# A change to a kernel

A Trainium2 kernel in raw Bass. Each change is traced through the code before it is run; then its result is given, and at the end why.

## The inputs

From the reference program:

~~~python
kernel_name = 'mk_decoder_preln_d1_seqx_r2_a2bd81'
~~~

The reference program's inputs, by name, type and shape:

~~~text
x: float32 [16, 512, 1024]
fside_S2_0: float32 [512]
ctx_2048: float32 [16, 512, 1024]
L0_attn_Wq: float32 [1024, 1024]
L0_attn_Wk: float32 [256, 1024]
L0_attn_Wv: float32 [256, 1024]
L0_attn_memory: float32 [256, 256]
L0_attn_memory_norm: float32 [256, 1]
L0_attn_memory_weight: float32 [1]
L0_xattn_k: float32 [64, 1024]
L0_ffn_weight: float32 [1024, 1024]
L0_ffn_weight_scale: float32 []
L0_ffn_bias: float32 [1024]
~~~

## The kernel

This version passes the check below. Parts that the changes do not touch are left out, as marked.

~~~python
import concourse.bass as bass
from concourse import mybir
from contextlib import ExitStack
P = 128
F32 = mybir.dt.float32
F16 = mybir.dt.float16
U32 = mybir.dt.uint32
ALU = mybir.AluOpType
ACT = mybir.ActivationFunctionType
AX_X = mybir.AxisListType.X
B, S, D = 16, 512, 1024
NQ, NH, DH = 4, 8, 32
DKV = NH * DH
E_ALL = D + 2 * DKV
ND = D // P
NS = S // P
NG = NQ * NH // 4
HX = 8
NHC = S // HX
LN_EPS = 1e-5
TOE_PARTS = 2 * NG
# ... lines 22 to 40 left out
class Count:
    def __init__(self, base=0):
        self.base, self.n = base, 0
    def next(self):
        v = self.base + self.n
        self.n += 1
        return v
# ... lines 48 to 79 stand in the diff
            return ctx.enter_context(nc.sbuf_tensor(name, shape, dt))
        def sem(name):
            return ctx.enter_context(nc.semaphore(name))
        ident = sb("a_ident", [P, P])
        w_hi = sb("a_w_hi", [P, ND, E_ALL], F16)
        w_lo = sb("a_w_lo", [P, ND, E_ALL], F16)
        xin = sb("a_xin", [P, NS, D])
        xres = sb("a_xres", [P, NS, D])
        xT_hi = sb("a_xT_hi", [P, ND, S], F16)
        xT_lo = sb("a_xT_lo", [P, ND, S], F16)
        qk_hi = sb("a_qk_hi", [P, 4, S], F16)
        qk_lo = sb("a_qk_lo", [P, 4, S], F16)
        qs = sb("a_qs", [P, NQ * NH, S], F16)
        ks = sb("a_ks", [P, NH, S], F16)
        v = sb("a_v", [P, NS, DKV])
        probs = sb("a_probs", [P, 2, 4, S])
        sumT = sb("a_sumT", [P, S])
        oT = sb("a_oT", [P, S])
        rsum = sb("a_rsum", [P, 2, 4 * NS])
        mixed = sb("a_mixed", [P, S])
        sq = sb("a_sq", [P, 4, S])
        eq = sb("a_eq", [P, 2, S])
        rq = sb("a_rq", [P, 2, S])
        mem = sb("a_mem", [P, 2, DKV + 1])
        ones = sb("a_ones", [P, DH])
        maxima = sb("a_max", [P, 2, 4, NS])
        mrow = sb("a_mrow", [16, 2, P], F16)
        stats = sb("a_stats", [P, NS, 2, 6])
        mv = sb("a_mv", [P, NS, 2])
        veps = sb("a_veps", [P, NS])
        rstd = sb("a_rstd", [P, NS])
        cell = sb("a_cell", [P, 1])
        mhalf = sb("a_mhalf", [P, NS])
        mixw = sb("a_mixw", [P, 8])
        den = sb("a_den", [P, 2, 2])
# ... lines 115 to 121 left out
        xres_in = sem("a_xres_in")
        x1_out = sem("a_x1_out")
        ready = sem("a_ready")
        filled = sem("a_filled")
        freed = sem("a_freed")
        pr_filled = sem("a_pr_filled")
        pr_freed = sem("a_pr_freed")
# ... lines 129 to 135 stand in the diff
        av_tick = sem("a_av_tick")
        av_done = sem("a_av_done")
        oT_done = sem("a_oT_done")
        mixed_done = sem("a_mixed_done")
        stats_done = sem("a_stats_done")
        rstd_done = sem("a_rstd_done")
        norm_done = sem("a_norm_done")
        dve_step = sem("a_dve_step")
        mix1 = sem("a_mix1")
        w_filled = sem("a_w_filled")
        w_hi_done = sem("a_w_hi_done")
        elu_step = sem("a_elu_step")
        bn_step = sem("a_bn_step")
        aggr_step = sem("a_aggr_step")
# ... lines 150 to 155 stand in the diff
        block = ctx.enter_context(nc.Block())
        def w_rows(n):
            if n < ND:
                return Wq[n * P:(n + 1) * P, :]
# ... lines 160 to 165 stand in the diff
            sp.dma_start(mixw[:, 0:1], memory_weight.rearrange("(a n) -> a n", a=1).to_broadcast([P, 1])).then_inc(const_in, 16)
            for c in range(2):
                sp.dma_start(mem[:, c, 0:DKV], memory[c * P:(c + 1) * P, :]).then_inc(const_in, 16)
                sp.dma_start(mem[:, c, DKV:DKV + 1], memory_norm[c * P:(c + 1) * P, :]).then_inc(const_in, 16)
            sp.dma_start(xin[:, :, :], x[0].rearrange("(t p) d -> p t d", p=P)).then_inc(xin_in, 16)
            for n in range(N_W):
                wait(sp, w_done, 2 * (n - 3))
                sp.dma_start(xres[:, n % 4, :], w_rows(n)).then_inc(w_in[n % 4], 16)
            sp.wait_ge(w_done, 2 * N_W)
            def batch(b, has_prev, has_next):
                if has_next:
# ... lines 177 to 203 stand in the diff
            nc.gpsimd.memset(ones[:, :], 1.0).then_inc(ready, 1)
            nc.gpsimd.memset(mhalf[:, :], -0.5).then_inc(ready, 1)
            pool.wait_ge(ready, 2)
            nc.gpsimd.memset(ks[3 * DH:3 * DH + 1, :, :], QK_S * QK_S).then_inc(ready, 1)
            pool.wait_ge(ready, 3)
# ... lines 209 to 212 left out
            def batch(b, has_prev, has_next):
                for t in range(8):
                    n = b * 8 + t
                    pool.wait_ge(elu_step, n + 1)
                    if t >= 4:
                        pool.wait_ge(filled, b * FILLS + ND + AT[f"am{t // 2 - 2}"])
                    elif has_prev:
                        pool.wait_ge(filled, b * FILLS + ND - (FILLS - AT[f"am{t // 2 + 2}"]))
                    nc.gpsimd.tensor_tensor(sq[:, t % 4, :], eq[:, t % 2, :], rq[:, t % 2, :], ALU.add).then_inc(sq_done, 1)
                if has_next:
                    norm_scale(b + 1)
            loop_first_last(pool, nb, 1, batch)
        @block.tensor
        def _(pe):
            pe.wait_ge(const_in, 16 * 6)
            pe.wait_ge(ready, 3)
            for n in range(N_W):
                pe.wait_ge(w_in[n % 4], 16 * (n // 4 + 1))
                for c in range(2):
                    wait(pe, w_done, 2 * n + c - 1)
                    for k in range(4):
                        m = nc.tensor.transpose(misc[c][:, k * P:(k + 1) * P], xres[:, n % 4, (4 * c + k) * P:(4 * c + k + 1) * P], ident[:, :])
                    m.then_inc(w_filled, 1)
            pe.wait_ge(w_done, 2 * N_W)
            def fill(f):
                n = f.next()
                wait(pe, freed, n - 1)
                return misc[(f.n - 1) % 2]
            def xn_transposes(f, kk):
                bank = fill(f)
                for st in range(NS):
                    m = nc.tensor.transpose(bank[:, st * P:(st + 1) * P], xin[:, st, kk * P:(kk + 1) * P], ident[:, :])
                m.then_inc(filled, 1)
            def three(out, lhs_hi, lhs_lo, rhs_hi, rhs_lo, first, last):
                nc.tensor.matmul(out, lhs_hi, rhs_hi, start=first, stop=False)
                nc.tensor.matmul(out, lhs_hi, rhs_lo, start=False, stop=False)
                return nc.tensor.matmul(out, lhs_lo, rhs_hi, start=False, stop=last)
            f0 = Count()
            pe.wait_ge(norm_done, NS)
            for kk in range(ND):
                xn_transposes(f0, kk)
            def batch(b, has_prev, has_next):
# ... lines 255 to 286 stand in the diff
                    return score[(tile.n - 1) % 2][:, 0, :]
# ... lines 288 to 294 stand in the diff
                            st = 2 * int(stage[1]) + s
                            for kk in range(ND):
                                if kk % 4 == 0:
                                    score_max(chunk // 4, chunk % 4, 2 * s + kk // 4)
                                m = three(bank[:, s * DKV:(s + 1) * DKV], xT_hi[:, kk, st * P:(st + 1) * P], xT_lo[:, kk, st * P:(st + 1) * P],
                                          w_hi[:, kk, D + DKV:E_ALL], w_lo[:, kk, D + DKV:E_ALL], kk == 0, kk == ND - 1)
                        m.then_inc(pr_filled, 1)
                    else:
                        e0 = (D if stage[0] == "k" else 0) + int(stage[1]) * P
                        bank = proj_bank()
                        for kk in range(ND):
                            if chunk is not None and kk % 2 == 0:
                                score_max(chunk // 4, chunk % 4, kk // 2)
# ... lines 308 to 314 stand in the diff
                    if (g, t, pair) == (0, 0, 0):
                        pe.wait_ge(pr_freed, (b + 1) * 12)
                    if t == 0 and pair == 0:
                        pe.wait_ge(ms_in[g % 2], 16 * (b * 4 + g // 2 + 1))
                    for i in range(2):
                        j = 2 * pair + i
                        m = nc.tensor.matmul(score[pair][:, i, :], ks[0:3 * DH + 1, (g % 2) * 4 + j, t * P:(t + 1) * P],
                                             qs[0:3 * DH + 1, 4 * g + j, :], start=True, stop=True)
                    m.then_inc(s2_filled, 1)
                def weighted(g, t):
                    tick = g * 4 + t
                    pe.wait_ge(exp_done, b * 64 + 2 * tick + 2)
                    if t == 0:
                        wait(pe, oT_done, 2 * (b * NG + g))
                    for j in range(4):
                        rows = slice(DH * j, DH * j + DH)
                        head = (g % 2) * 4 + j
                        nc.tensor.matmul(ps_av[rows, :], v[:, t, head * DH:(head + 1) * DH], probs[:, tick % 2, j, :], start=(t == 0), stop=(t == 3))
                def summed(g, t):
                    tick = g * 4 + t
                    for j in range(4):
# ... lines 336 to 351 stand in the diff
                        last = (g, t - 1) if t else (g - 1, 3)
                        if t == 1 and g + 1 < NG:
                            max_rows(g + 1)
                        scores(g, t, 0)
                        if more:
# ... lines 357 to 362 stand in the diff
                        if more:
                            score_max(g + 2, t, 2)
                        if last[0] >= 0:
                            summed(*last)
                        if more:
                            score_max(g + 2, t, 3)
                        if has_next and (g, t) in XT_AT:
                            kk = XT_AT[g, t]
                            if kk == 0:
# ... lines 372 to 385 stand in the diff
            act.wait_ge(const_in, 16 * 6)
            nc.scalar.activation(mixw[:, 1:2], mixw[:, 0:1], ACT.Exp, scale=-1.0).then_inc(mix1, 1)
            for n in range(2 * N_W):
                act.wait_ge(w_filled, n + 1)
                dst = w_hi[:, 4 * (n % 2):4 * (n % 2) + 4, (n // 2) * P:(n // 2 + 1) * P]
                nc.scalar.activation(dst, misc[n % 2][:, :].rearrange("p (k e) -> p k e", k=4), ACT.Copy, scale=W_S).then_inc(w_hi_done, 1)
            def xn_hi(n_fill, slot, kk):
                act.wait_ge(filled, n_fill + 1)
                nc.scalar.activation(xT_hi[:, kk, :], misc[slot][:, :], ACT.Copy, scale=XN_S).then_inc(hi_done, 1)
            for kk in range(ND):
                xn_hi(kk, kk % 2, kk)
            def batch(b, has_prev, has_next):
                f = Count(b * FILLS + ND)
                for stage in PROJ:
                    f.n += 4 * (s1_chunk(stage) is not None)
                    if stage[0] in "kq":
                        tile = int(stage[1]) + (2 if stage[0] == "q" else 0)
# ... lines 403 to 411 stand in the diff
                            wait(act, sq_done, b * 8 + t - 1)
                            nc.scalar.activation(eq[:, t % 2, :], bank, ACT.Exp, scale=1.0 / (XN_S * W_S))
# ... lines 414 to 420 stand in the diff
                        act.wait_ge(filled, out_end)
                    elif has_prev:
                        act.wait_ge(filled, b * FILLS + ND)
                    nc.scalar.activation(oT[:, :], ps_av[:, :], ACT.Copy).then_inc(oT_done, 1)
                    nc.scalar.activation(sumT[:, :], ps_sum[:, :], ACT.Copy).then_inc(oT_done, 1)
                for g in range(NG):
                    for t in range(NS):
                        tick = g * 4 + t
                        for pair in range(2):
                            n = b * 64 + 2 * tick + pair
                            act.wait_ge(s2_filled, n + 1)
                            if pair == 0:
                                if tick >= 2:
                                    back = tick - 2
                                    if back % 4 == 3:
                                        act.wait_ge(av_done, b * NG + back // 4 + 1)
                                    else:
                                        act.wait_ge(av_tick, b * NG * 3 + (back // 4) * 3 + back % 4 + 1)
                                elif has_prev:
                                    act.wait_ge(av_done, b * NG)
                            nc.scalar.activation(probs[:, tick % 2, 2 * pair:2 * pair + 2, :], score[pair][:, :, :], ACT.Exp,
                                                 scale=DH ** -0.5 / (QK_S * QK_S)).then_inc(exp_done, 1)
                        if t == 1 and g + 1 < NG:
# ... lines 444 to 449 stand in the diff
                            n = f.next()
                            xn_hi(n, (f.n - 1) % 2, XT_AT[g, t])
                        if t == 2 and g > 0:
# ... lines 453 to 463 stand in the diff
            dve.wait_ge(mix1, 1)
            nc.vector.tensor_scalar(mixw[:, 2:3], mixw[:, 1:2], 1.0, None, ALU.add).then_inc(dve_step, 1)
            dve.wait_ge(dve_step, 1)
            nc.vector.reciprocal(mixw[:, 3:4], mixw[:, 2:3]).then_inc(dve_step, 1)
            dve.wait_ge(dve_step, 2)
            nc.vector.tensor_scalar(mixw[:, 4:5], mixw[:, 3:4], -1.0, 1.0, ALU.mult, ALU.add).then_inc(dve_step, 1)
            dve.wait_ge(dve_step, 3)
            for n in range(2 * N_W):
                dve.wait_ge(w_hi_done, n + 1)
                rows = (slice(None), slice(4 * (n % 2), 4 * (n % 2) + 4), slice((n // 2) * P, (n // 2 + 1) * P))
                nc.vector.scalar_tensor_tensor(out=w_lo[rows], in0=misc[n % 2][:, :].rearrange("p (k e) -> p k e", k=4), scalar=W_S,
                                               in1=w_hi[rows], op0=ALU.mult, op1=ALU.subtract).then_inc(w_done, 1)
            def bn(n, st):
                if st == 0:
                    dve.wait_ge(xin_in, 16 * (n + 1))
                for h in range(2):
                    nc.vector.bn_stats(out=stats[:, st, h, :], in_=xin[:, st, h * 512:(h + 1) * 512]).then_inc(bn_step, 1)
                wait_on_cell(nc, cell[:, :], dve, bn_step, n * 2 * NS + 2 * st + 2)
                nc.vector.bn_aggr(out=mv[:, st, :], in_=stats[:, st, :, :]).then_inc(aggr_step, 1)
                if st == NS - 1:
                    dve.wait_ge(aggr_step, n * NS + NS)
                    nc.vector.tensor_scalar(veps[:, :], mv[:, :, 1], LN_EPS, None, ALU.add).then_inc(stats_done, 1)
            def normalise(n, st):
                dve.wait_ge(rstd_done, n + 1)
                nc.vector.tensor_scalar(xin[:, st, :], xin[:, st, :], mv[:, st, 0:1], rstd[:, st:st + 1], ALU.subtract, ALU.mult).then_inc(norm_done, 1)
            def xn_lo(n_fill, n_hi, slot, kk):
                dve.wait_ge(hi_done, n_hi + 1)
                nc.vector.scalar_tensor_tensor(out=xT_lo[:, kk, :], in0=misc[slot][:, :], scalar=XN_S, in1=xT_hi[:, kk, :],
                                               op0=ALU.mult, op1=ALU.subtract).then_inc(freed, 1)
            for st in range(NS):
                bn(0, st)
            for st in range(NS):
                normalise(0, st)
            for kk in range(ND):
                xn_lo(kk, kk, kk % 2, kk)
# ... lines 499 to 523 stand in the diff
                        dve.wait_ge(ms_in[g % 2], 16 * (b * 4 + g // 2))
# ... lines 525 to 547 stand in the diff
                        dve.wait_ge(hi_done, his.next() + 1)
                        if stage[0] == "q":
                            dve.wait_ge(eq_done, b * 8 + tile - 1)
                        nc.vector.scalar_tensor_tensor(out=qk_lo[:, tile % 4, :], in0=bank, scalar=QK_S / (XN_S * W_S),
                                                       in1=qk_hi[:, tile % 4, :], op0=ALU.mult, op1=ALU.subtract).then_inc(pr_freed, 1)
                        if stage[0] == "q":
                            e = eq[:, tile % 2, :]
                            nc.vector.tensor_scalar(e, e, 1.0, 0.0, ALU.subtract, ALU.min).then_inc(elu_step, 1)
                    elif stage[0] == "v":
                        i = int(stage[1])
# ... lines 558 to 574 stand in the diff
                            normalise(b + 1, t)
                        if has_next and (g, t) in XT_AT:
# ... lines 577 to 586 stand in the diff
        nc.sbuf_tensor("f_k", [NHC, P + D], F32) as kf,
        nc.sbuf_tensor("f_hi", [NHC, P + D], F16) as k_hi,
        nc.sbuf_tensor("f_lo", [NHC, P + D], F16) as k_lo,
        nc.semaphore("f_zero") as zeroed,
        nc.semaphore("f_in") as k_in,
        nc.semaphore("f_split") as split,
        nc.semaphore("f_out") as k_out,
        nc.Block() as block,
    ):
        @block.vector
        def _(dve):
# ... lines 598 to 600 left out
            nc.vector.tensor_scalar(k_hi[:, :], kf[:, :], T_S, None, ALU.mult).then_inc(split, 1)
            dve.wait_ge(split, 1)
            nc.vector.scalar_tensor_tensor(out=k_lo[:, :], in0=kf[:, :], scalar=T_S, in1=k_hi[:, :],
                                           op0=ALU.mult, op1=ALU.subtract).then_inc(split, 1)
# ... lines 605 to 611 left out
def copy_toeplitz(sp, k_pad, toeplitz, toe_done, part):
    h0 = part * NHC // TOE_PARTS
    for half in range(2):
        rows = k_pad[half, h0, P:]
        shifted = bass.AP(rows.tensor, rows.offset, [[P + D, NHC // TOE_PARTS], [-1, P], [1, D]])
        sp.dma_start(toeplitz[h0:h0 + NHC // TOE_PARTS, :, half, :], shifted).then_inc(toe_done, 16)
def conv_phase(nc, x1, ctx_in, toeplitz, toe_done, skip, ident_in, x2, absmax, moments, nh):
    NL = D // P
    NP = HX * P
    with ExitStack() as ctx:
        def sb(name, shape, dt=F32):
            return ctx.enter_context(nc.sbuf_tensor(name, shape, dt))
        def sem(name):
            return ctx.enter_context(nc.semaphore(name))
        ident = sb("c_ident", [P, P])
        xh = sb("c_xh", [P, 2, D])
        ch = sb("c_ch", [P, 2, D])
        xres = sb("c_xres", [P, 2, D])
# ... lines 630 to 642 left out
        oT = sb("c_oT", [P, 2, NL, P])
# ... lines 644 to 686 left out
        def _(sp):
            sp.dma_start(ident[:, :], ident_in).then_inc(const_in, 16)
# ... lines 689 to 698 left out
            def channel(h, pair, q, has_prev, has_next, ahead):
                if has_next:
                    if has_prev:
                        sp.wait_ge(y_done, h * NL)
                    load_filter(h + 1, 1 - q)
                if ahead:
                    sp.wait_ge(res_done, h + 1)
                    if not has_prev:
                        sp.wait_ge(tr_filled, 4)
                    load_rows(h + 2, q)
                if has_prev:
                    sp.wait_ge(bk_read, 2 * h)
                    sp.dma_start(x2[h - 1], xres[:, 1 - q, :]).then_inc(x2_out[1 - q], 16)
            channel_loop(sp, nh, channel)
            sp.wait_ge(bk_read, 2 * nh)
            sp.dma_start(x2[nh - 1], xres[:, (nh - 1) % 2, :]).then_inc(x2_out[(nh - 1) % 2], 16)
# ... lines 715 to 717 left out
        def _(pool):
            nc.gpsimd.memset(mhalf[:, :], -0.5).then_inc(ready, 1)
            pool.wait_ge(const_in, 32)
            nc.gpsimd.tensor_scalar(skp[:, :, :], skp[:, :, :], T_S, None, ALU.mult).then_inc(skp_done, 1)
            pool.wait_ge(ready, 1)
            pool.wait_ge(skp_done, 1)
            def skip_share(h, q):
                pool.wait_ge(tr_read, 4 * (h + 1))
                n = Count(h * 6)
                nc.gpsimd.tensor_tensor(st1[:, :, :], vT[:, :, :], gT[:, q, :, :], ALU.mult).then_inc(skip_step, 1)
                pool.wait_ge(skip_step, n.next() + 1)
                s = st1[:, :, :].rearrange("p c (b i) -> p (c b) i", i=HX)
                w = skp[:, h, :].unsqueeze(1).to_broadcast([P, P, HX])
                nc.gpsimd.tensor_tensor(s, s, w, ALU.mult).then_inc(skip_step, 1)
                for width in (4, 2, 1):
                    pool.wait_ge(skip_step, n.next() + 1)
                    nc.gpsimd.tensor_tensor(s[:, :, 0:width], s[:, :, 0:width], s[:, :, width:2 * width], ALU.add).then_inc(skip_step, 1)
                pool.wait_ge(skip_step, n.next() + 1)
                nc.gpsimd.tensor_tensor(sterm[:, q, :, :].rearrange("p c (b j) -> p (c b) j", j=HX),
                                        uT[:, q, :, :].rearrange("p c (b j) -> p (c b) j", j=HX),
                                        s[:, :, 0:1].to_broadcast([P, P, HX]), ALU.mult).then_inc(skip_step, 1)
                n.next()
# ... lines 740 to 745 left out
            def sum_block(h, q, a):
                n = Count(h * NL * 3 + a * 3)
# ... lines 748 to 750 left out
                nc.gpsimd.tensor_tensor(tr[:, 0:512], zz[:, 0:512], zz[:, 512:1024], ALU.add).then_inc(tree_step, 1)
                pool.wait_ge(tree_step, n.next() + 1)
                nc.gpsimd.tensor_tensor(tr[:, 0:256], tr[:, 0:256], tr[:, 256:512], ALU.add).then_inc(tree_step, 1)
                pool.wait_ge(tree_step, n.next() + 1)
                nc.gpsimd.tensor_tensor(tr[:, 0:128], tr[:, 0:128], tr[:, 128:256], ALU.add).then_inc(tree_step, 1)
                pool.wait_ge(tree_step, n.next() + 1)
                nc.gpsimd.tensor_tensor(oT[:, q, a, :], tr[:, 0:128], sterm[:, q, a, :], ALU.add).then_inc(o_done, 1)
# ... lines 758 to 760 left out
            def channel(h, pair, q, has_prev, has_next, ahead):
                for a in range(NL):
                    if a == 2 and has_next:
                        skip_share(h + 1, 1 - q)
                    if a == 3 and has_prev:
# ... lines 766 to 772 left out
        def _(pe):
            pe.wait_ge(const_in, 32)
            def forward(h, q):
                pe.wait_ge(vh_done, h + 1)
                for src in range(2):
                    if src:
                        pe.wait_ge(c_in[q], pair_count(h, q))
                    for c in range(2):
                        wait(pe, tr_read, 4 * h + 2 * src + c - 1)
                        for k in range(4):
                            cols = slice((4 * c + k) * P, (4 * c + k + 1) * P)
                            m = nc.tensor.transpose(bankT[c][:, k * P:(k + 1) * P], vh[:, cols] if src == 0 else ch[:, q, cols], ident[:, :])
                        m.then_inc(tr_filled, 1)
            def backward(h, q):
                for c in range(2):
                    pe.wait_ge(o_done, h * NL + 4 * c + 4)
                    wait(pe, bk_read, 2 * h + c - 1)
                    for k in range(4):
                        m = nc.tensor.transpose(bankT[2 + c][:, k * P:(k + 1) * P], oT[:, q, 4 * c + k, :], ident[:, :])
                    m.then_inc(bk_filled, 1)
            def conv(h, q, a):
                wait(pe, z_done, h * NL + a - 1)
                for c in range(a + 1):
# ... lines 796 to 799 left out
                    for wt, src, first, last in ((wt_hi, u_hi, True, False), (wt_hi, u_lo, False, False), (wt_lo, u_hi, False, True)):
                        for n in range(2):
                            m = nc.tensor.matmul(y[a % 2][:, n, :], wt, src[:, q, c, n * 512:(n + 1) * 512],
                                                 start=(first and c == 0), stop=(last and c == a))
# ... lines 804 to 816 left out
        def _(act):
# ... lines 818 to 832 left out
            def residual(h, q):
# ... lines 834 to 836 left out
                nc.scalar.activation(xres[:, q, :], xh[:, q, :], ACT.Copy).then_inc(res_done, 1)
# ... lines 838 to 854 left out
        def _(dve):
            def normalise(h, q):
# ... lines 857 to 862 left out
                nc.vector.tensor_scalar(veps[:, 0:1], mv[:, 1:2], LN_EPS, None, ALU.add).then_inc(veps_done, 1)
            def normalise_end(h, q):
                dve.wait_ge(rstd_done, h + 1)
                wait(dve, tr_filled, 4 * h - 2)
                nc.vector.tensor_scalar(vh[:, :], xh[:, q, :], mv[:, 0:1], rstd[:, :], ALU.subtract, ALU.mult).then_inc(vh_done, 1)
# ... lines 868 to 879 left out
            def gate(h, q, a):
                dve.wait_ge(y_done, h * NL + a + 1)
                wait(dve, tree_step, 3 * (h * NL + a - 1) - 2)
                nc.vector.tensor_tensor(z[:, a % 2, :].rearrange("p (i b j) -> p i b j", i=HX, j=HX),
                                        y[a % 2][:, :, :].rearrange("p n (i b j) -> p (n i) b j", i=HX // 2, j=HX),
                                        gT[:, q, a, :].rearrange("p (b i) -> p i b", i=HX).unsqueeze(3).to_broadcast([P, HX, B, HX]),
                                        ALU.mult).then_inc(z_done, 1)
            def add_result(h, q):
                dve.wait_ge(res_done, h + 1)
                for c in range(2):
                    dve.wait_ge(bk_filled, 2 * h + c + 1)
                    part = xres[:, q, c * 512:(c + 1) * 512]
                    nc.vector.tensor_tensor(part, part, bankT[2 + c][:, :], ALU.add).then_inc(bk_read, 1)
                for c in range(2):
                    dve.wait_ge(bk_read, 2 * h + c + 1)
                    nc.vector.bn_stats(out=stats2[:, c, :], in_=xres[:, q, c * 512:(c + 1) * 512]).then_inc(bn2_step, 1)
# ... lines 896 to 898 left out
                nc.vector.tensor_scalar(veps[:, 1:2], mv2[:, 1:2], LN_EPS, None, ALU.add).then_inc(veps2_done, 1)
            def largest(h, q):
                dve.wait_ge(rstd2_done, h + 1)
                nc.vector.tensor_scalar(zn[:, :], xres[:, q, :], mv2[:, 0:1], mv2[:, 1:2], ALU.subtract, ALU.mult).then_inc(zn_done, 1)
# ... lines 903 to 948 left out
def ffn_phase(nc, x2, weight, weight_scale, bias, ident_in, absmax, moments, out, nt):
    NT3 = 3
    with ExitStack() as ctx:
        def sb(name, shape, dt=F32):
            return ctx.enter_context(nc.sbuf_tensor(name, shape, dt))
        def sem(name):
            return ctx.enter_context(nc.semaphore(name))
        ident = sb("g_ident", [P, P])
# ... lines 957 to 974 left out
        bank = [ctx.enter_context(nc.psum_tensor(f"g_b{i}", [P, 512], F32)) for i in range(2)]
# ... lines 976 to 999 left out
        rows_out = out.rearrange("b (h i) d -> h b i d", i=HX)
        @block.sync
        def _(sp):
            sp.dma_start(ident[:, :], ident_in).then_inc(const_in, 16)
# ... lines 1004 to 1010 left out
            def tile(n, quad, r):
# ... lines 1012 to 1016 left out
                sp.dma_start(rows_out[n], res[:, r % 2, :]).then_inc(stored[r % 2], 16)
# ... lines 1018 to 1021 left out
        def _(pool):
            nc.gpsimd.memset(ones[:, :], 1.0).then_inc(ones_done, 1)
            pool.wait_ge(const_in, 48)
            def tile(n, quad, r):
                pool.wait_ge(x_in[r], 16 * (quad + 1))
                wait(pool, res_done, n - 1)
                nc.gpsimd.tensor_tensor(xb[:, r % 2, :], xt[:, r, :], bias_all[:, :], ALU.add).then_inc(xb_done, 1)
            quad_loop(pool, nt, tile)
        @block.tensor
        def _(pe):
# ... lines 1032 to 1039 left out
            pe.wait_ge(w_done, 2 * ND)
            pe.wait_ge(top_step, 1)
            nc.tensor.matmul(bank[0][0:1, 0:P], top[:, :], ident[:, :], start=True, stop=True).then_inc(top_T, 1)
# ... lines 1043 to 1066 left out
        def _(act):
            act.wait_ge(const_in, 48)
            nc.scalar.activation(wscale[:, 1:2], wscale[:, 0:1], ACT.Copy, scale=W_S).then_inc(ws_done, 1)
            nc.scalar.activation(ident16[:, :], ident[:, :], ACT.Copy).then_inc(id16_done, 1)
            act.wait_ge(ws_done, 1)
            for n in range(2 * ND):
                act.wait_ge(w_filled, n + 1)
                dst = w_hi[:, 4 * (n % 2):4 * (n % 2) + 4, (n // 2) * P:(n // 2 + 1) * P]
                nc.scalar.activation(dst, bank[n % 2][:, :].rearrange("p (k e) -> p k e", k=4), ACT.Copy, scale=wscale[:, 1:2]).then_inc(w_hi_done, 1)
# ... lines 1076 to 1081 left out
        def _(dve):
            for n in range(2 * ND):
                dve.wait_ge(w_hi_done, n + 1)
                part = (slice(None), slice(4 * (n % 2), 4 * (n % 2) + 4), slice((n // 2) * P, (n // 2 + 1) * P))
                nc.vector.scalar_tensor_tensor(out=w_lo[part], in0=bank[n % 2][:, :].rearrange("p (k e) -> p k e", k=4), scalar=wscale[:, 1:2],
                                               in1=w_hi[part], op0=ALU.mult, op1=ALU.subtract).then_inc(w_done, 1)
            nc.vector.reduce_max(top[:, :], absmax[:, 0:nt], AX_X).then_inc(top_step, 1)
            dve.wait_ge(top_T, 1)
            nc.vector.reduce_max(row[:, P:P + 1], bank[0][0:1, 0:P], AX_X).then_inc(top_step, 1)
            dve.wait_ge(top_step, 2)
            nc.vector.tensor_scalar(row[:, P + 1:P + 2], row[:, P:P + 1], 1.0 / 448.0, 1e-7, ALU.mult, ALU.max).then_inc(top_step, 1)
            dve.wait_ge(top_step, 3)
            nc.vector.reciprocal(row[:, P + 2:P + 3], row[:, P + 1:P + 2]).then_inc(top_step, 1)
# ... lines 1095 to 1097 left out
            nc.vector.tensor_scalar(gain[:, 0:nt], moments[:, 0:nt, 1], inv[:, :], None, ALU.mult).then_inc(top_step, 1)
            dve.wait_ge(top_step, 6)
            def quantise(n, quad, r):
                dve.wait_ge(x_in[r], 16 * (quad + 1))
                s = Count(n * 3)
                nc.vector.tensor_scalar(zt[:, r % 2, :], xt[:, r, :], moments[:, n, 0:1], gain[:, bass.ds(n, 1)], ALU.subtract, ALU.mult).then_inc(z_step, 1)
                dve.wait_ge(z_step, s.next() + 1)
                nc.vector.tensor_scalar(power[:, r % 2, :].bitcast(U32), zt[:, r % 2, :].bitcast(U32), 0x7F800000, None, ALU.bitwise_and).then_inc(z_step, 1)
                dve.wait_ge(z_step, s.next() + 1)
                nc.vector.tensor_scalar(power[:, r % 2, :], power[:, r % 2, :], 2.0 ** -6, 1.5 * 2.0 ** 20, ALU.max, ALU.mult).then_inc(z_step, 1)
                dve.wait_ge(z_step, s.next() + 1)
                nc.vector.tensor_tensor(zt[:, r % 2, :], zt[:, r % 2, :], power[:, r % 2, :], ALU.add).then_inc(sum_step, 1)
# ... lines 1110 to 1114 left out
            def tile(n, quad, r):
# ... lines 1116 to 1120 left out
                nc.vector.scalar_tensor_tensor(out=res[:, r % 2, :], in0=acc[r % 2][:, :, :].rearrange("p a n -> p (a n)"), scalar=1.0 / W_S,
                                               in1=xb[:, r % 2, :], op0=ALU.mult, op1=ALU.add).then_inc(res_done, 1)
# ... lines 1123 to 1134 left out
def decoder_layer(nc, x, skip, context, Wq, Wk, Wv, memory, memory_norm, memory_weight, k, weight, weight_scale, bias, ident, out):
    x1 = nc.dram_tensor("x1_rows", [B, S, D], F32).ap()
    x2 = nc.dram_tensor("x2_rows", [NHC, P, D], F32).ap()
    k_pad = nc.dram_tensor("filter_halves", [2, NHC, P + D], F16).ap()
# ... lines 1139 to 1150 left out
def kernel(**inputs):
# ... lines 1152 to 1162 left out
    ident = np.eye(P, dtype=np.float32)
# ... lines 1164 to 1169 left out
~~~

## The check

Each version is built for the chip and then run in the instruction-level simulator with its race detector on. The run must end, and the outputs must be finite and agree with the reference within bounds. A version can fail by a data race, a semaphore race, a deadlock, NaN or inf, wrong values, a read of memory that it has not written, or a refusal by the build. The simulator fills memory that was never written with NaN and refuses most reads of bytes that still belong to an earlier tile.

## Change 1, to the kernel above

~~~diff
--- before.py
+++ after.py
@@ -48,32 +48,30 @@
     def now(self):
         return self.base + self.n
 def s1_chunk(stage):
-    order = ["q2", "q3", "q4", "q5", "q6", "q7", "v0", "v1"]
+    order = ["q4", "q5", "am1", "q6", "q7", "am2", "v0", "v1"]
     return order.index(stage) if stage in order else None
-PROJ = ["k0", "k1", "q0", "q1", "q2", "q3", "am0", "q4", "q5", "am1", "q6", "q7", "am2", "v0", "v1"]
+PROJ = ["k0", "k1", "q0", "q1", "q2", "q3", "am0", "q4", "q5", "am1", "q6", "q7", "rows0", "am2", "v0", "v1"]
 def fill_plan(has_next):
     n, at = 0, {}
     for stage in PROJ:
-        n += 4 * (stage[:2] == "am")
+        n += 4 * (stage[:2] == "am") + 4 * (s1_chunk(stage) is not None) + (stage == "rows0")
         at[stage] = n
-        n += 4 * (s1_chunk(stage) is not None)
-    n += 1
-    at["rows", 0] = n
+    at["rows", 0] = at["rows0"]
     for g in range(NG):
         for t in range(NS):
             if t == 1 and g + 1 < NG:
                 n += 1
                 at["rows", g + 1] = n
             n += 4 * (g + 2 < NG)
+            n += g == NG - 1
+            at["am3"] = n
             if has_next and (g, t) in XT_AT:
                 n += 1
                 at["xt"] = n
             n += 2 * (t == 2 and g > 0)
-    n += 4
-    at["am3"] = n
     at["all"] = n + 2
     return at
-XT_AT = {(2, 1): 0, (3, 1): 1, (4, 1): 2, (5, 1): 3, (6, 1): 4, (6, 3): 5, (7, 1): 6, (7, 3): 7}
+XT_AT = {(2, 1): 0, (3, 1): 1, (4, 1): 2, (5, 1): 3, (5, 3): 4, (6, 1): 5, (6, 3): 6, (7, 1): 7}
 def attention_phase(nc, x, Wq, Wk, Wv, memory, memory_norm, memory_weight, ident_in, k_pad, toeplitz, toe_done, x1, nb):
     with ExitStack() as ctx:
         def sb(name, shape, dt=F32):
@@ -129,7 +127,7 @@
         hi_done = sem("a_hi_done")
         eq_done = sem("a_eq_done")
         sq_done = sem("a_sq_done")
-        stacked = [sem(f"a_stacked{i}") for i in range(4)]
+        stacked = [sem(f"a_stacked{i}") for i in range(2)]
         ms_in = [sem(f"a_ms_in{i}") for i in range(2)]
         s2_filled = sem("a_s2_filled")
         exp_done = sem("a_exp_done")
@@ -150,6 +148,7 @@
         mem_step = sem("a_mem_step")
         quot_step = sem("a_quot_step")
         AT = fill_plan(True)
+        assert AT["all"] % 2 == 0 and ND % 2 == 0
         FILLS = AT["all"]
         HIS = 2 + 8 + 8
         N_W = E_ALL // P
@@ -160,6 +159,8 @@
             if n < ND + 2:
                 return Wk[(n - ND) * P:(n - ND + 1) * P, :]
             return Wv[(n - ND - 2) * P:(n - ND - 1) * P, :]
+        def stack_count(b, n):
+            return 16 * 12 * (b * [3, 2][n % 2] + n // 2 + 1)
         @block.sync
         def _(sp):
             sp.dma_start(ident[:, :], ident_in).then_inc(const_in, 16)
@@ -177,27 +178,32 @@
                     sp.wait_ge(filled, b * FILLS + ND - (FILLS - AT["xt"]) if has_prev else ND)
                     sp.dma_start(xin[:, :, :], x[b + 1].rearrange("(t p) d -> p t d", p=P)).then_inc(xin_in, 16)
                 if has_prev:
-                    sp.wait_ge(x1_out, 16 * b)
-                sp.dma_start(xres[:, :, :], x[b].rearrange("(t p) d -> p t d", p=P)).then_inc(xres_in, 16)
-                for n in range(10):
-                    sp.wait_ge(pr_freed, b * 12 + n + 1)
+                    store(b - 1, b * NG)
+                for n in range(5):
+                    sp.wait_ge(pr_freed, b * 12 + 2 * n + 2)
                     for j in range(4):
-                        rows = slice(DH * j, DH * j + DH)
-                        hi, lo = qk_hi[rows, n % 4, :], qk_lo[rows, n % 4, :]
-                        if n < 2:
-                            dst, mid, last = ks[:, 4 * n + j, :], hi, lo
+                        rows, slots = slice(DH * j, DH * j + DH), slice(2 * (n % 2), 2 * (n % 2) + 2)
+                        hi, lo = qk_hi[rows, slots, :], qk_lo[rows, slots, :]
+                        if n == 0:
+                            dst, mid, last = ks[:, j:j + 5:4, :], hi, lo
                         else:
-                            dst, mid, last = qs[:, 4 * (n - 2) + j, :], lo, hi
+                            dst, mid, last = qs[:, 8 * (n - 1) + j:8 * (n - 1) + j + 5:4, :], lo, hi
                         for at, half in ((0, hi), (DH, mid), (2 * DH, last)):
-                            sp.dma_start(dst[at:at + DH], half).then_inc(stacked[n % 4], 16)
+                            sp.dma_start(dst[at:at + DH], half).then_inc(stacked[n % 2], 16)
+                    if n == 1:
+                        if has_prev:
+                            sp.wait_ge(x1_out, 16 * b)
+                        sp.dma_start(xres[:, :, :], x[b].rearrange("(t p) d -> p t d", p=P)).then_inc(xres_in, 16)
                 for g in range(NG):
                     sp.wait_ge(freed, b * FILLS + ND + fill_plan(has_next)["rows", g])
                     sp.dma_start(qs[3 * DH:3 * DH + 1, 4 * g:4 * g + 4, :], mrow[:, g % 2, :]).then_inc(ms_in[g % 2], 16)
                     if not (has_prev and has_next):
                         copy_toeplitz(sp, k_pad, toeplitz, toe_done, g + (NG if has_prev else 0))
-                sp.wait_ge(mixed_done, (b + 1) * NG)
+            def store(b, mixes):
+                sp.wait_ge(mixed_done, mixes)
                 sp.dma_start(x1[b].rearrange("(t p) d -> p t d", p=P), xres[:, :, :]).then_inc(x1_out, 16)
             loop_first_last(sp, nb, 1, batch)
+            store(nb - 1, nb * NG)
             sp.wait_ge(x1_out, 16 * nb)
         @block.gpsimd
         def _(pool):
@@ -255,32 +261,40 @@
                 f = Count(b * FILLS + ND)
                 scored = {}
                 pe.wait_ge(hi_done, (b + 1) * 8 + b * 10)
-                if not has_prev:
-                    pe.wait_ge(freed, ND)
+                pe.wait_ge(freed, b * FILLS + ND - 2 if has_prev else ND)
                 def score_max(g, chunk, c):
                     if chunk == 0 and c == 0:
                         if g == 0:
-                            for n in range(2):
-                                pe.wait_ge(stacked[n], stack_count(b, n))
-                        n = g + 2
-                        pe.wait_ge(stacked[n % 4], stack_count(b, n))
+                            pe.wait_ge(stacked[0], stack_count(b, 0))
+                        n = g // 2 + 1
+                        pe.wait_ge(stacked[n % 2], stack_count(b, n))
                     bank = fill(f)
                     nc.tensor.matmul(bank[:, :], qs[0:3 * DH, 4 * g + chunk, c * P:(c + 1) * P], ks[0:3 * DH, (g % 2) * 4 + chunk, :],
                                      start=True, stop=True).then_inc(filled, 1)
                     scored[g] = f.n
-                def mem_products(qq):
-                    pe.wait_ge(sq_done, b * 8 + 2 * qq + 2)
-                    for st in range(NS):
-                        bank = fill(f)
-                        for c in range(2):
-                            m = nc.tensor.matmul(bank[:, 0:DKV + 1], sq[:, (2 * qq + c) % 4, st * P:(st + 1) * P], mem[:, c, :],
-                                                 start=(c == 0), stop=(c == 1))
-                        m.then_inc(filled, 1)
+                def mem_products(qq, st):
+                    if st == 0:
+                        pe.wait_ge(sq_done, b * 8 + 2 * qq + 2)
+                    bank = fill(f)
+                    for c in range(2):
+                        m = nc.tensor.matmul(bank[:, 0:DKV + 1], sq[:, (2 * qq + c) % 4, st * P:(st + 1) * P], mem[:, c, :],
+                                             start=(c == 0), stop=(c == 1))
+                    m.then_inc(filled, 1)
                 def max_rows(g):
                     pe.wait_ge(freed, f.base + scored[g])
                     bank = fill(f)
                     nc.tensor.matmul(bank[0:16, 0:P], maxima[:, g % 2, :, :].rearrange("p j s -> p (j s)"), ident[:, :],
                                      start=True, stop=True).then_inc(filled, 1)
+                def out_transposes(g, f, copies):
+                    pe.wait_ge(oT_done, copies)
+                    bank = fill(f)
+                    for st in range(NS):
+                        m = nc.tensor.matmul(bank[:, 4 * st:4 * st + 4], sumT[:, st * P:(st + 1) * P], ident[:, 0:P:DH], start=True, stop=True)
+                    m.then_inc(filled, 1)
+                    bank = fill(f)
+                    for st in range(NS):
+                        m = nc.tensor.transpose(bank[:, st * P:(st + 1) * P], oT[:, st * P:(st + 1) * P], ident[:, :])
+                    m.then_inc(filled, 1)
                 tile = Count(b * 12)
                 def proj_bank():
                     wait(pe, pr_freed, tile.next() - 1)
@@ -288,7 +302,12 @@
                 for stage in PROJ:
                     chunk = s1_chunk(stage)
                     if stage[:2] == "am":
-                        mem_products(int(stage[2]))
+                        for st in range(NS):
+                            if chunk is not None:
+                                score_max(chunk // 4, chunk % 4, st)
+                            mem_products(int(stage[2]), st)
+                    elif stage == "rows0":
+                        max_rows(0)
                     elif stage[0] == "v":
                         bank = proj_bank()
                         for s in range(2):
@@ -308,7 +327,8 @@
                             m = three(bank, w_hi[:, kk, e0:e0 + P], w_lo[:, kk, e0:e0 + P], xT_hi[:, kk, :], xT_lo[:, kk, :],
                                       kk == 0, kk == ND - 1)
                         m.then_inc(pr_filled, 1)
-                max_rows(0)
+                    if stage == "k0" and has_prev:
+                        out_transposes(NG - 1, Count(b * FILLS + ND - 2), 2 * b * NG)
                 def scores(g, t, pair):
                     n = b * 64 + (g * 4 + t) * 2 + pair
                     wait(pe, exp_done, n - 1)
@@ -336,16 +356,6 @@
                         rows = slice(DH * j, DH * j + DH)
                         m = nc.tensor.matmul(ps_sum[rows, :], ones[:, :], probs[:, tick % 2, j, :], start=(t == 0), stop=(t == 3))
                     m.then_inc(av_done if t == 3 else av_tick, 1)
-                def out_transposes(g):
-                    pe.wait_ge(oT_done, 2 * (b * NG + g + 1))
-                    bank = fill(f)
-                    for st in range(NS):
-                        m = nc.tensor.matmul(bank[:, 4 * st:4 * st + 4], sumT[:, st * P:(st + 1) * P], ident[:, 0:P:DH], start=True, stop=True)
-                    m.then_inc(filled, 1)
-                    bank = fill(f)
-                    for st in range(NS):
-                        m = nc.tensor.transpose(bank[:, st * P:(st + 1) * P], oT[:, st * P:(st + 1) * P], ident[:, :])
-                    m.then_inc(filled, 1)
                 for g in range(NG):
                     for t in range(NS):
                         more = g + 2 < NG
@@ -357,6 +367,8 @@
                             score_max(g + 2, t, 0)
                         if last[0] >= 0:
                             weighted(*last)
+                        if g == NG - 1:
+                            mem_products(3, t)
                         if more:
                             score_max(g + 2, t, 1)
                         scores(g, t, 1)
@@ -372,14 +384,11 @@
                                 pe.wait_ge(norm_done, (b + 2) * NS)
                             xn_transposes(f, kk)
                         if t == 2 and g > 0:
-                            out_transposes(g - 1)
+                            out_transposes(g - 1, f, 2 * (b * NG + g))
                 weighted(NG - 1, 3)
                 summed(NG - 1, 3)
-                mem_products(3)
-                out_transposes(NG - 1)
-            def stack_count(b, n):
-                uses = [3, 3, 2, 2]
-                return 16 * 12 * (b * uses[n % 4] + n // 4 + 1)
+                if not has_next:
+                    out_transposes(NG - 1, f, 2 * (b + 1) * NG)
             loop_first_last(pe, nb, 1, batch)
         @block.scalar
         def _(act):
@@ -403,9 +412,9 @@
                         bank = score[tile % 2][:, 0, :]
                         act.wait_ge(pr_filled, b * 12 + tile + 1)
                         if tile >= 4:
-                            act.wait_ge(stacked[tile % 4], stack_count(b, tile - 4))
+                            act.wait_ge(stacked[tile // 2 % 2], stack_count(b, tile // 2 - 2))
                         elif has_prev:
-                            act.wait_ge(stacked[tile % 4], prev_count(b, tile % 4))
+                            act.wait_ge(stacked[tile // 2], 16 * 12 * b * [3, 2][tile // 2])
                         nc.scalar.activation(qk_hi[:, tile % 4, :], bank, ACT.Copy, scale=QK_S / (XN_S * W_S)).then_inc(hi_done, 1)
                         if stage[0] == "q":
                             t = tile - 2
@@ -414,7 +423,8 @@
                             nc.scalar.activation(rq[:, t % 2, :], bank, ACT.Relu, scale=1.0 / (XN_S * W_S)).then_inc(eq_done, 1)
                     elif stage[0] == "a":
                         f.n += 4
-                f.n += 1
+                    elif stage == "rows0":
+                        f.n += 1
                 def copy_sums(g):
                     act.wait_ge(av_done, b * NG + g + 1)
                     if g > 0:
@@ -444,6 +454,8 @@
                             f.n += 1
                         if g + 2 < NG:
                             f.n += 4
+                        if g == NG - 1:
+                            f.n += 1
                         if t == 0 and g > 0:
                             copy_sums(g - 1)
                         if has_next and (g, t) in XT_AT:
@@ -453,11 +465,6 @@
                             f.n += 2
                             out_end = f.now()
                 copy_sums(NG - 1)
-            def stack_count(b, n):
-                uses = [3, 3, 2, 2]
-                return 16 * 12 * (b * uses[n % 4] + n // 4 + 1)
-            def prev_count(b, n):
-                return 16 * 12 * b * [3, 3, 2, 2][n]
             loop_first_last(act, nb, 1, batch)
         @block.vector
         def _(dve):
@@ -499,25 +506,23 @@
             def batch(b, has_prev, has_next):
                 f = Count(b * FILLS + ND)
                 his = Count(b * HIS + ND)
-                def bank_ready():
+                def bank_ready(f=f):
                     n = f.next()
                     dve.wait_ge(filled, n + 1)
                     return misc[(f.n - 1) % 2]
-                def maxima_of(g, chunk):
-                    for c in range(4):
-                        bank = bank_ready()
-                        nc.vector.reduce_max(maxima[:, g % 2, chunk, c:c + 1], bank[:, :], AX_X).then_inc(freed, 1)
-                def mem_mix(qq):
-                    for st in range(NS):
-                        bank = bank_ready()
-                        k = Count(b * 32 + (qq * 4 + st) * 2)
-                        nc.vector.reciprocal(den[:, st % 2, 0:1], bank[:, DKV:DKV + 1]).then_inc(mem_step, 1)
-                        dve.wait_ge(mem_step, k.next() + 1)
-                        nc.vector.tensor_scalar(den[:, st % 2, 1:2], den[:, st % 2, 0:1], mixw[:, 3:4], None, ALU.mult).then_inc(mem_step, 1)
-                        dve.wait_ge(mem_step, k.next() + 1)
-                        part = xres[:, st, qq * DKV:(qq + 1) * DKV]
-                        nc.vector.scalar_tensor_tensor(out=part, in0=bank[:, 0:DKV], scalar=den[:, st % 2, 1:2], in1=part,
-                                                       op0=ALU.mult, op1=ALU.add).then_inc(freed, 1)
+                def maximum_of(g, chunk, c):
+                    bank = bank_ready()
+                    nc.vector.reduce_max(maxima[:, g % 2, chunk, c:c + 1], bank[:, :], AX_X).then_inc(freed, 1)
+                def mem_mix(qq, st):
+                    bank = bank_ready()
+                    k = Count(b * 32 + (qq * 4 + st) * 2)
+                    nc.vector.reciprocal(den[:, st % 2, 0:1], bank[:, DKV:DKV + 1]).then_inc(mem_step, 1)
+                    dve.wait_ge(mem_step, k.next() + 1)
+                    nc.vector.tensor_scalar(den[:, st % 2, 1:2], den[:, st % 2, 0:1], mixw[:, 3:4], None, ALU.mult).then_inc(mem_step, 1)
+                    dve.wait_ge(mem_step, k.next() + 1)
+                    part = xres[:, st, qq * DKV:(qq + 1) * DKV]
+                    nc.vector.scalar_tensor_tensor(out=part, in0=bank[:, 0:DKV], scalar=den[:, st % 2, 1:2], in1=part,
+                                                   op0=ALU.mult, op1=ALU.add).then_inc(freed, 1)
                 def rows_out(g):
                     bank = bank_ready()
                     if g >= 2:
@@ -525,23 +530,23 @@
                     elif has_prev:
                         dve.wait_ge(ms_in[g % 2], 16 * (b * 4))
                     nc.vector.tensor_scalar(mrow[:, g % 2, :], bank[0:16, 0:P], -1.0 / (QK_S * QK_S), None, ALU.mult).then_inc(freed, 1)
-                def attn_mix(g):
-                    bank = bank_ready()
-                    n = b * NG + g
+                def attn_mix(g, n, f):
+                    bank = bank_ready(f)
                     nc.vector.reciprocal(rsum[:, 0, :], bank[:, 0:4 * NS]).then_inc(freed, 1)
                     dve.wait_ge(freed, f.now())
                     nc.vector.tensor_scalar(rsum[:, 1, :], rsum[:, 0, :], mixw[:, 4:5], None, ALU.mult).then_inc(quot_step, 1)
                     dve.wait_ge(quot_step, n + 1)
-                    bank = bank_ready()
+                    bank = bank_ready(f)
                     nc.vector.tensor_tensor(mixed[:, :].rearrange("p (h d) -> p h d", d=DH), bank[:, :].rearrange("p (h d) -> p h d", d=DH),
                                             rsum[:, 1, :].unsqueeze(2).to_broadcast([P, 4 * NS, DH]), ALU.mult).then_inc(freed, 1)
                     part = xres[:, :, g * P:(g + 1) * P]
                     dve.wait_ge(freed, f.now())
                     nc.vector.tensor_tensor(part, part, mixed[:, :].rearrange("p (s e) -> p s e", s=NS), ALU.add).then_inc(mixed_done, 1)
                 for stage in PROJ:
-                    c = s1_chunk(stage)
-                    if c is not None:
-                        maxima_of(c // 4, c % 4)
+                    chunk = s1_chunk(stage)
+                    if chunk is not None and stage[0] != "a":
+                        for c in range(4):
+                            maximum_of(chunk // 4, chunk % 4, c)
                     if stage[0] in "kq":
                         tile = int(stage[1]) + (2 if stage[0] == "q" else 0)
                         bank = score[tile % 2][:, 0, :]
@@ -558,17 +563,26 @@
                         dve.wait_ge(pr_filled, b * 12 + 10 + i + 1)
                         nc.vector.tensor_scalar(v[:, 2 * i:2 * i + 2, :], score[i][:, 0, :].rearrange("p (s e) -> p s e", s=2),
                                                 1.0 / (XN_S * W_S), None, ALU.mult).then_inc(pr_freed, 1)
+                    elif stage == "rows0":
+                        rows_out(0)
                     else:
                         if stage == "am0":
                             dve.wait_ge(xres_in, 16 * (b + 1))
-                        mem_mix(int(stage[2]))
-                rows_out(0)
+                        for st in range(NS):
+                            if chunk is not None:
+                                maximum_of(chunk // 4, chunk % 4, st)
+                            mem_mix(int(stage[2]), st)
+                    if stage == "k0" and has_prev:
+                        attn_mix(NG - 1, b * NG - 1, Count(b * FILLS + ND - 2))
                 for g in range(NG):
                     for t in range(NS):
                         if t == 1 and g + 1 < NG:
                             rows_out(g + 1)
                         if g + 2 < NG:
-                            maxima_of(g + 2, t)
+                            for c in range(4):
+                                maximum_of(g + 2, t, c)
+                        if g == NG - 1:
+                            mem_mix(3, t)
                         if has_next and g == 0:
                             bn(b + 1, t)
                         if has_next and g == 1:
@@ -577,10 +591,10 @@
                             n = f.next()
                             xn_lo(n, his.next(), (f.n - 1) % 2, XT_AT[g, t])
                         if t == 2 and g > 0:
-                            attn_mix(g - 1)
-                mem_mix(3)
-                attn_mix(NG - 1)
-                assert f.n == FILLS - (0 if has_next else ND), f.n
+                            attn_mix(g - 1, b * NG + g - 1, f)
+                if not has_next:
+                    attn_mix(NG - 1, (b + 1) * NG - 1, f)
+                assert f.n == fill_plan(has_next)["all"] - 2 * has_next, f.n
             loop_first_last(dve, nb, 1, batch)
 def filter_phase(nc, k, k_pad):
     with (
~~~

### Trace

1. Hunks in order.
 - `s1_chunk`, `PROJ`, `fill_plan`, `XT_AT`: score-max chunks move to q4, q5, am1, q6, q7, am2, v0, v1. A `rows0` stage is added, am3 goes inside group 7, and the transposes are re-timed.
 - `stacked`: four semaphores become two; a shared `stack_count` is added.
 - SP: stacking goes in tile pairs. The store of x1[b-1] moves into batch b, and the xres load goes after pair 1.
 - PE: `score_max` waits, `mem_products` per st, the last `out_transposes` deferred past k0 of the next batch, an extra `freed` wait.
 - ACT: stacked waits and fill counting.
 - DVE: `maximum_of`, `mem_mix` per st, `attn_mix` with an explicit count, and the assert.

2. Fill totals. PROJ gives 3·4 for am0..am2, 8·4 for the chunks and 1 for rows0, so 45. The groups give 7 rows, 6·4·4 = 96 maxima, 4 for am3, 8 transposes and 7·2 = 14. That is 174, and `at["all"] = n + 2` is 176. Without a next batch it is 168. DVE consumes 174 against 176 - 2, or 166 + 2 against 168. The assert on `f.n` holds, and 176 and ND = 8 are even.

3. Does each engine see the fills in one order? In am1, PE issues `score_max(..., st)` then `mem_products(..., st)`; DVE does `maximum_of` then `mem_mix`. In group 7 PE goes max_rows (not at g = 7), `mem_products(3, t)`, transposes at t=1, outputs at t=2. DVE follows with mem_mix, xn_lo, attn_mix. ACT adds `f.n += 1` for g = 7 before its `xn_hi`, and +1 at `rows0`. For v stages kk%4 gives c = 0,1 then 2,3, four in all. The orders agree.

4. Deferred fills. Batch b-1 ends at index b·176 + 8 - 2. PE after k0 uses `Count(b * FILLS + ND - 2)`, whose f.n = 1 gives misc[0]. The earlier count ended at 174, so misc[0] is indeed next; then misc[1]. Batch b's own f then starts at base b·176 + 8 with misc[0]. `fill` waits for `freed` at n-1, so the bank two fills back is released. In `attn_mix`, the first freed wait is b·176 + 7, exactly the count after the reciprocal. `quot_step` with n = b·8 - 1 waits b·8, also exact.

5. Could the deferral deadlock? SP in batch b first waits mixed_done b·8. That needs DVE after k0, which needs ACT's k0 copy, which waits stacked[0] ≥ 192·3b: pairs 0, 2 and 4 of the earlier batch, already issued. PE's deferred transposes need oT_done 2·b·8 from the ACT's `copy_sums(NG - 1)` at the previous batch's end. None of these needs a DMA that SP issues after the store. SP then sends pair 0 after pr_freed 12b+2. Tile 4 needs pair 0 only; no cycle.

6. oT and sumT reuse. `copy_sums(0)` in batch b waits filled b·176 + 8, which includes both deferred fills, so PE has finished reading. Next, `weighted(0,0)` waits oT_done 2·b·8, hence ps_av was copied. In later groups `out_end` is taken after the +2.

7. xres. The store waits mixed_done b·8, including the deferred group 7. The load waits x1_out 16b, and am0 on DVE waits xres_in 16(b+1). The load follows pair 1, needing tiles 2 and 3 only, while am0 follows tile 5. In batch 0 SP already waited `w_done, 2 * N_W`, so weight staging is over. The last batch is stored by `store(nb - 1, nb * NG)` and awaited at 16·nb.

8. Stack indexing. Pair n=0 writes ks heads j and j+4 from slots 0 and 1. Pair n=4, j=3 writes `qs[:, 27:32:4]`, heads 27 and 31, from slots 0:2, tiles 8 and 9. Shapes [32,2,S] match on both sides, and partitions stay in dim 0. Group g uses pair g//2 + 1: groups 0,1 use pair 1 and group 7 uses pair 4. The targets cover partitions 0–95 only; row 96 keeps its own ms DMA.

9. Stacked counting, as DMAs on one queue do not finish in order. Pairs 0,2,4 share stacked[0]: 192·(3b + 1, 2, 3). Pairs 1,3 share stacked[1]: 192·(2b + 1, 2). Can pair 2 increments fill pair 0's count? Pair 2 is issued after pr_freed for tiles 4 and 5. ACT writes tile 4 only after `stack_count(b, 0)`. Tile 6 waits pair 1, tile 8 waits pair 2, and tiles 0 and 2 of the next batch wait 192·3b and 192·2b. One pair per semaphore is in flight, consistent with the Trainium skill's DMA page, where only the full increment means landed data. DVE's qk_lo writes follow through hi_done.

10. qs and ks overwrites against old scores: batch b pairs start after batch b projections, which follow the old score matmuls in PE order with pr_filled, then pr_freed. The score banks are free at k0, because `weighted(NG - 1, 3)` waited exp_done 64(b+1).

11. sq slots. Pool t=4,5 waits am0's fills, t=6,7 am1's, and the next batch's t=2,3 waits AT["am3"], now 174, taken after the last `mem_products(3, 3)`. am3 uses slots 2 and 3 after sq_done 8b+8. Does q7 stall? ACT wants sq_done 8b+6, pool t=5, whose am0 wait is met earlier on PE.

12. Maxima and rows0. Group 0 ends at q6, q7 starts group 1, and `max_rows(0)` waits freed of `scored[0]`. Group 2 overwrites slot 0 only after `rows_out(0)` saw its fill. SP's `rows, 0` equals at["rows0"], counted after the matmul.

13. xT. The last transpose is now at (7,1). SP's xin reload uses the recomputed AT["xt"]. PE waits all hi_done and freed b·176 + 6, which covers xT_lo. The freed wait needs only the old batch's DVE work, so it is reachable.

14. xres on DVE in group 7: `attn_mix(6)` at t=2 writes columns 768–895 of all st, and `mem_mix(3, 3)` then updates st 3. Is that read stale? It has mem_step waits on two later DVE operations before its read. In the other direction, `attn_mix` waits freed f.now(), beyond mem_mix's own increment. With a strict FIFO queue and these waits, the adds are ordered, and addition order changes only rounding.

15. Build side. `f=f` binds after f exists, `store` is defined before the loop runs, and `x1[b - 1]` resembles `x2[h - 1]`. No buffer grows, and two semaphores go away.

16. Weighing. No fault surfaced. The riskiest new access is the deferred `attn_mix(NG - 1)` into xres beside the store and reload, closed by `sp.wait_ge(mixed_done, mixes)` and `sp.wait_ge(x1_out, 16 * b)`. The forecast is a pass.

Verdict before the run: it passes the check (chance of passing: 90 in 100).

### Result

The version passed the check.

## Why change 1 passed

A near version failed with a data race:

~~~text
RaceCondition: Single-core race (core 0)
READ(a_xT_lo) without proper synchronization with prior op WRITE(a_xT_lo) which is DVE instruction #320, but this READ is only synchronized with DVE instructions through #315.
Prior Instruction I-7001 : DVE TensorScalarPtr wait:S[a_hi_done]>=26 out=[dt.float16@a_xT_lo_set+3584:[[4096, 128], [1, 512]]] in=[dt.float32@a_ps1_set:[[512, 128], [1, 512]], 16, dt.float16@a_xT_hi_set+3584:[[4096, 128], [1, 512]]] op0=AluOpType.mult reverse0=False op1=AluOpType.subtract reverse1=False apply_transpose=False is_tensor_scalar_addr=False is_scalar_tensor_tensor=True is_tensor_tensor_scan=False negate_second_output=False  update:S[a_freed]++1
[cut]
~~~

From that version to this one:

~~~diff
--- before.py
+++ after.py
@@ -72,5 +72,5 @@
     at["all"] = n + 2
     return at
-XT_AT = {(2, 1): 0, (3, 1): 1, (4, 1): 2, (5, 1): 3, (6, 1): 4, (6, 3): 5, (7, 1): 6, (7, 3): 7}
+XT_AT = {(2, 1): 0, (3, 1): 1, (4, 1): 2, (5, 1): 3, (5, 3): 4, (6, 1): 5, (6, 3): 6, (7, 1): 7}
 def attention_phase(nc, x, Wq, Wk, Wv, memory, memory_norm, memory_weight, ident_in, k_pad, toeplitz, toe_done, x1, nb):
     with ExitStack() as ctx:
@@ -262,6 +262,5 @@
                 scored = {}
                 pe.wait_ge(hi_done, (b + 1) * 8 + b * 10)
-                if not has_prev:
-                    pe.wait_ge(freed, ND)
+                pe.wait_ge(freed, b * FILLS + ND - 2 if has_prev else ND)
                 def score_max(g, chunk, c):
                     if chunk == 0 and c == 0:
~~~

The weakest point is the start of batch b. `three` reads all eight slots of `xT_lo` for k0, but `pe.wait_ge(hi_done, ...)` covers only `xT_hi`. The low halves come from DVE's `xn_lo`, whose completion is counted by `freed`. Six fills used to follow the last transpose: the change moves the four of am3 into group 7 and defers the two output fills past k0.

The line that holds is `pe.wait_ge(freed, b * FILLS + ND - 2 if has_prev else ND)`. For b = 1 it waits for 176 + 8 - 2 = 182, which is 8 prologue fills plus all 174 fills of batch 0.

In the near version, has_prev had no such wait, and `(7, 3): 7` made slot 7 the last fill, index 181. Its own `fill` asks only for `freed` 180. The message fits: a write to `a_xT_lo` at offset 3584 = 7·512, waiting for `a_hi_done` 26 = 8 + 10 + 8, is unordered with a read. The reader is not printed; likely it is a k0 matmul.

With `(7, 1): 7` that fill is index 177, and the last fill's wait for 180 covers it, so by the code either edit alone would order the read (not run). The rule is from the code and the message: a reader must be ordered after its own writer's last write, and a wait that covers only another operand's writer does not do it; here the wait on `freed`, which the writer increments, does.

On a chip. No chip run of this version is shown, and a pass in the simulator leaves that open.

The trace in hindsight. The forecast was right. Step 13 decides it: PE waits for "freed b·176 + 6, which covers xT_lo". Recounted for b = 1, that is 182 = 8 + 174, so the last low half is included.

The fill totals 174, 176 and 168, the deferred base, and the `stacked` values of 192 per pair all recount correctly. One wording in step 5 is false: when `has_next` holds, SP in batch b does not wait for `mixed_done` first. It first waits for `filled` and sends the `xin` load. That wait needs only fills up to the previous batch's last transpose, so the conclusion of no cycle stands.

Step 16 names the deferred `attn_mix` into `xres` as the riskiest access. The near run broke at the `xT_lo` read, which step 13 had closed briefly. The passing result settles, for the simulator, the doubts on `stacked` reuse, on the late store and reload of `xres`, and on the deferred bank order. Step 4 takes `wait` as an ordinary wait; its body is left out.

To carry over. When trailing work is deferred past the next iteration's first reads, list the waits it carried and check that every operand read there, low halves as well as high, is still ordered after its own writer's last write.
